# A change to a kernel

A Trainium2 kernel in raw Bass. Each change is traced through the code before it is run; then its result is given, and at the end why.

## The inputs

From the reference program:

~~~python
kernel_name = 'mk_gnn_resnorm_d1_gnn_r8_a9337d'
_drawn_inputs = setup_inputs
def setup_inputs(seed: int=0):
    np.random.seed(seed)
    _w = jnp.asarray
    def _rec_inputs():
        import jax
        import jax.numpy as jnp
        _gk = jax.random.key(seed)
        x = -0.000202 + 1 * jax.random.normal(jax.random.fold_in(_gk, 1), (12500, 64), jnp.float32)
        _s = jax.random.randint(jax.random.fold_in(_gk, 2), (100000,), 0, 12500, jnp.int32)
        _d = jax.random.randint(jax.random.fold_in(_gk, 3), (100000,), 0, 12500, jnp.int32)
        _loop = jnp.arange(12500, dtype=jnp.int32)
        src = jnp.concatenate([_s, _d, _loop])
        dst = jnp.concatenate([_d, _s, _loop])
        _o = jnp.argsort(dst, stable=True)
        src = src[_o]
        dst = dst[_o]
        edge_attr_16 = -5.3897e-05 + 0.999841 * jax.random.normal(jax.random.fold_in(_gk, 11), (212500, 16), jnp.float32)
        return (x, src, dst, edge_attr_16)
    x, src, dst, edge_attr_16 = _rec_inputs()
    def _L0_gnn_setup():
        import jax, jax.numpy as jnp
        import numpy as np
        N, E, D, ED, H, O = (12500, 200000, 64, 16, 64, 64)
        key = jax.random.key(seed)
        ks = jax.random.split(key, 8)
        fan_in = 2 * D + ED
        s = 1.0 / np.sqrt(fan_in)
        return {'x': jax.random.normal(ks[0], (N, D), dtype=jnp.float32), 'edge_attr': jax.random.normal(ks[1], (E, ED), dtype=jnp.float32), 'edge_index': jax.random.randint(ks[2], (2, E), 0, N, dtype=jnp.int32), 'W1': jax.random.normal(ks[3], (fan_in, H), dtype=jnp.float32) * s, 'b1': jnp.zeros((H,), dtype=jnp.float32), 'W2': jax.random.normal(ks[4], (2 * H + ED, H), dtype=jnp.float32) * s, 'b2': jnp.zeros((H,), dtype=jnp.float32), 'W3': jax.random.normal(ks[5], (2 * H + ED, O), dtype=jnp.float32) * s, 'b3': jnp.zeros((O,), dtype=jnp.float32)}
    _L0_gnn_all = _L0_gnn_setup()
    _L0_gnn_in = {k: v for k, v in _L0_gnn_all.items() if k in ('W1', 'b1', 'W2', 'b2', 'W3', 'b3')}
    del _L0_gnn_all
    return {'x': x, 'src': src, 'dst': dst, 'edge_attr_16': edge_attr_16, 'L0_gnn_W1': _L0_gnn_in['W1'], 'L0_gnn_b1': _L0_gnn_in['b1'], 'L0_gnn_W2': _L0_gnn_in['W2'], 'L0_gnn_b2': _L0_gnn_in['b2'], 'L0_gnn_W3': _L0_gnn_in['W3'], 'L0_gnn_b3': _L0_gnn_in['b3']}
def setup_inputs(seed=0):
    import zlib
    import numpy as np
    out = dict(_drawn_inputs(seed))
    spreads = {'L0_gnn_b1': (0.0, 0.1), 'L0_gnn_b2': (0.0, 0.577), 'L0_gnn_b3': (0.0, 0.8)}
    factors = {}
    for name, (base, spread) in spreads.items():
        noise = np.random.default_rng([zlib.crc32(name.encode()), seed]).standard_normal(out[name].shape)
        drawn = base * np.exp(spread * noise) if base else spread * noise
        out[name] = jnp.asarray(drawn.astype(out[name].dtype))
    for name, factor in factors.items():
        out[name] = (out[name] * factor).astype(out[name].dtype)
    return out
~~~

## The kernel

This version passes the check below. Parts that the changes do not touch are left out, as marked.

~~~python
import concourse.bass as bass
from concourse import mybir
from contextlib import ExitStack
def gnn_kernel(nc, x, src, dst, edge_attr, weights, out):
    fp32 = mybir.dt.float32
    bf16 = mybir.dt.bfloat16
    fp16 = mybir.dt.float16
    fp8 = mybir.dt.float8e4
    i32 = mybir.dt.int32
    u8 = mybir.dt.uint8
    ALU = mybir.AluOpType
    ACT = mybir.ActivationFunctionType
    X = mybir.AxisListType.X
    N, D = x.shape
    E, ED = edge_attr.shape
    P = nc.NUM_PARTITIONS
    LAYERS = len(weights)
    L = 125
    TILES = N // L
    T = 4
    B = T * L
    BATCHES = TILES // T
    W = 5
    CHUNKS = B // W
    ALL_CHUNKS = N // W
    KEYS = TILES * W
    COLS = KEYS + W
    assert TILES * L == N and CHUNKS == TILES and BATCHES * T == TILES
    FAR = 125
    DENSE = B - FAR
    NEAR = 5
    GW = DENSE // NEAR
    BUILDS = DENSE // W
    PIECES = 5
    SPAN = BATCHES // PIECES
    RUN = L // SPAN
    PIECE = BUILDS // RUN
    LISTS = PIECES * PIECE
    assert PIECES * SPAN == BATCHES and RUN * SPAN == L and PIECE * RUN == BUILDS
    COLUMNS = (TILES + 1) * DENSE
    BLOCK = -(-COLUMNS // 4) * 4
    PIECE_AT = [0, 16, 24, 32, 40]
    WORDS = TILES * DENSE // 2
    PAUSES = [0, 6, 12]
    QUARTERS = [0, 24, 50, 74, TILES]
    J = 11
    FJ = 18
    ROWS = [0, 112, L]
    PER_BATCH = NEAR + 1
    GROUPS = BATCHES * PER_BATCH
    GROUP_CHUNKS = GW // W
    GROUP = P * J
    FAR_GROUP = P * FJ
    STEPS = E // P
    TABLE = -(-(STEPS + 1) // 4) * 4
    TABLE_Q = TABLE // 4
    BANK = 512
    assert TABLE_Q <= BANK and COLS <= BANK and E % P and NEAR * GROUP_CHUNKS * W == DENSE
    PARTS = 3
    EXACT = 87.0
    ROUND = 12582912.0
    EPS = 1e-5
    DMA = 16
    LOWS = 5
    KEY_RING = 7
    RING = 4
    BUILD = 5
    AROWS = 3 * ED + 1
    OWN = D + AROWS
    UNIT = 10
    UNITS = TILES // UNIT
    SUM_AFTER = [1, 3, 4, 6, 8, 9]
    FIRST_MASK_AT = 5
    MASK_AT = [BUILDS * u // UNITS + 3 for u in SUM_AFTER[0:NEAR]]
    FAR_MASK_AT = [18, 42, 57]
    NODES_AT = [63, 66, 68, 70, 72]
    GATHERS = [FJ * k // NEAR for k in range(NEAR + 1)]
    FAR_PIECE = FJ // len(FAR_MASK_AT)
    assert FAR_PIECE * len(FAR_MASK_AT) == FJ
    assert BUILDS % LOWS == 0 and len(SUM_AFTER) == PER_BATCH and NODES_AT[-1] < BUILDS
    S = D + ED + 1
    rows_d = [nc.dram_tensor(f"rows_{n}", (BATCHES, L, T, D), fp32).ap() for n in range(1, LAYERS)]
    feats = [x] + [nc.dram_tensor(f"feats_{n}", (N, D), fp32).ap() for n in range(1, LAYERS)]
    counts = nc.dram_tensor("counts", (BATCHES, L, WORDS), bf16).ap()
    parts_d = [nc.dram_tensor(f"parts_{n}", (N, PARTS * D), bf16).ap() for n in range(LAYERS)]
    attr_sums = nc.dram_tensor("attr_sums", (BATCHES, AROWS, B), fp32).ap()
    starts_d = nc.dram_tensor("starts", (L * LISTS,), fp32).ap()
    far_starts_d = nc.dram_tensor("far_starts", (BATCHES,), fp32).ap()
    slow_acc = nc.dram_tensor("slow_acc", (N, S), fp32).ap()
    ctx = ExitStack()
    with ctx:
        def sb(name, shape, dt=fp32):
            return ctx.enter_context(nc.sbuf_tensor(name, shape, dt))
        def sem(name):
            return ctx.enter_context(nc.semaphore(name))
        parts_flat = sb("parts", [P, 2 * TILES * PARTS * D], bf16)
        parts = parts_flat[:, :].rearrange("p (k t a d) -> p k t a d", k=2, t=TILES, a=PARTS)
        blocks_flat = sb("blocks", [P, 2 * BLOCK], fp8)
        blocks = blocks_flat[:, :].rearrange("p (k c) -> p k c", k=2)[:, :, 0:COLUMNS].rearrange("p k (t s) -> p k t s", s=DENSE)
        block_words = blocks_flat[:, :].bitcast(bf16).rearrange("p (k c) -> p k c", k=2)
        block_codes = blocks_flat[:, :].bitcast(u8).rearrange("p (k c) -> p k c", k=2)[:, :, TILES * DENSE:COLUMNS]
        SLOT = T * PARTS * D
        second = parts_flat[:, TILES * PARTS * D:2 * TILES * PARTS * D]
        slots = second.bitcast(fp32).rearrange("p (b c) -> p b c", b=BATCHES)
        keys = slots[:, :, 0:BUILDS]
        lows = second.rearrange("p (b c) -> p b c", b=BATCHES)[:, :, 2 * BUILDS:3 * BUILDS]
        x_stage = slots[0:L, :, SLOT // 2 - T * D:SLOT // 2].rearrange("p b (t d) -> p b t d", d=D)
        assert 3 * BUILDS <= SLOT - 2 * T * D
        from_one = sb("from_one", [P, KEYS], fp16)
        ident = sb("ident", [P, P])
# ... lines 111 to 113 left out
        masks = sb("masks", [P, 2, J, GW], bf16)
        attr_stage = sb("attr_stage", [P, RING, FJ * ED])
        attr_parts = sb("attr_parts", [P, 2, FJ, AROWS + 1], bf16)
        dst_stage = sb("dst_stage", [P, RING, J], i32)
        group_start = sb("group_start", [1, GROUPS], i32)
        far_rows = sb("far_rows", [P, 2, FJ, PARTS * D], bf16)
# ... lines 120 to 147 left out
        def early(width, dt, rows=L):
            at = cursor[0]
            cursor[0] += width * 4
            assert cursor[0] <= 2 * BLOCK
            return blocks_flat[0:rows, at:at + width * 4].bitcast(dt)
# ... lines 153 to 170 left out
        ps = ctx.enter_context(nc.psum_tensor("ps", [P, 8, BANK], fp32))
        build = ps[:, 0:BUILD, :]
        def acc_ps(g, at=slice(0, DENSE)):
            return ps[:, 5 if g < BATCHES or g % 2 else 0, at]
# ... lines 175 to 180 left out
        def per_node(v):
            return v.rearrange("p (t a) -> p t a", a=1).to_broadcast([L, T, D])
# ... lines 183 to 208 left out
        attr_landed = [sem(f"attr_landed{s}") for s in range(RING)]
# ... lines 210 to 214 left out
        attr_split = sem("attr_split")
        attr_left = sem("attr_left")
        attr_summed = sem("attr_summed")
        far_summed = sem("far_summed")
        rested = sem("rested")
# ... lines 220 to 247 left out
        ALL = LAYERS * BATCHES
        LAST = (LAYERS - 1) * BATCHES
        def slow_buf(at, width, dt=fp32, rows=P):
            return blocks_flat[0:rows, at * 4:(at + width) * 4].bitcast(dt)
        ZERO = TILES * S
# ... lines 253 to 261 left out
        AT = ZERO + 3 * S + 2 * P + 3
# ... lines 263 to 277 left out
        TURNS = STEPS + 1
        LEFT_OVER = E - STEPS * P
# ... lines 280 to 300 left out
        slow_tile_seen = sem("slow_tile_seen")
        def slow_turns(engine, layer, turn):
            turn(0, layer * TURNS, P)
            with engine.Fori(1, STEPS) as i:
                turn(i, i + layer * TURNS, P)
            turn(STEPS, layer * TURNS + STEPS, LEFT_OVER)
        def slow_sp(sp):
            sp.wait_ge(slow_cleared, 1)
            for layer, (w, b) in enumerate(weights):
                if layer:
                    sp.wait_ge(slow_stored, (layer * TILES + 1) * DMA)
                sp.dma_start(slow_w[0:D + ED, :], w[D:2 * D + ED, :]).then_inc(slow_w_loaded, DMA)
                sp.dma_start(slow_w[D + ED:S, :], b.rearrange("(a d) -> a d", a=1)).then_inc(slow_w_loaded, DMA)
                sp.dma_start(slow_acc.rearrange("(p t) c -> p (t c)", p=L), slow_zero).then_inc(slow_zeroed, DMA)
                def turn(i, n, count):
                    if not isinstance(i, int) or i:
                        sp.wait_ge(slow_scattered[layer], i * DMA)
                    base = i * P
                    sp.dma_start(slow_src[0:count, :], src[bass.ds(base, count)].rearrange("(e a) -> e a", a=1)
                                 ).then_inc(slow_loaded[layer][0], DMA)
                    sp.dma_start(slow_dst[0:count, :], dst[bass.ds(base, count)].rearrange("(e a) -> e a", a=1)
                                 ).then_inc(slow_loaded[layer][1], DMA)
                    sp.dma_start(slow_rows[0:count, D:D + ED], edge_attr[bass.ds(base, count), :]
                                 ).then_inc(slow_loaded[layer][2], DMA)
# ... lines 325 to 335 left out
            sp.wait_ge(slow_stored, (LAYERS * TILES + 1) * DMA)
        def slow_pool(pool):
            for layer in range(LAYERS):
                pool.wait_ge(slow_zeroed, (layer + 1) * DMA)
                def turn(i, n, count):
                    for loaded in slow_loaded[layer]:
                        pool.wait_ge(loaded, (i + 1) * DMA)
                    pool.sem_inc(slow_seen, 1)
                    nc.gpsimd.indirect_dma_start(
                        slow_rows[0:count, 0:D], None, feats[layer],
                        bass.IndirectOffsetOnAxis(ap=slow_src[0:count, 0:1], axis=0)).then_inc(slow_gathered[layer], DMA)
                    nc.gpsimd.indirect_dma_start(
                        slow_old[0:count, :], None, slow_acc,
                        bass.IndirectOffsetOnAxis(ap=slow_dst[0:count, 0:1], axis=0)).then_inc(slow_gathered[layer], DMA)
                    pool.wait_ge(slow_new_ready, n + 1)
                    pool.sem_inc(slow_seen, 1)
                    nc.gpsimd.indirect_dma_start(
# ... lines 353 to 355 left out
        def slow_act(act):
            with act.Fori(0, TILES) as t:
                act.wait_ge(slow_var, t + 1)
                nc.scalar.activation(std[:, 0:1], var[:, 0:1], ACT.Sqrt, bias=eps[0:L, 0:1], scale=1.0 / D
                                     ).then_inc(slow_std, 1)
        def slow_dve(dve):
# ... lines 362 to 364 left out
            for layer in range(LAYERS):
                def turn(i, n, count):
                    dve.wait_ge(slow_loaded[layer][1], (i + 1) * DMA)
                    nc.vector.tensor_copy(slow_dst_f[0:count, :], slow_dst[0:count, :])
                    nc.vector.tensor_copy(slow_wide[0:count, :], slow_dst[0:count, 0:1].to_broadcast([count, P])
                                          ).then_inc(slow_dst_ready, 1)
                    dve.wait_ge(slow_turned, n + 1)
                    nc.vector.tensor_scalar(slow_same[0:count, 0:count], slow_turn_ps[0:count, 0:count],
                                            slow_dst_f[0:count, 0:1], None, ALU.is_equal).then_inc(slow_same_ready, 1)
                    dve.wait_ge(slow_total, n + 1)
                    dve.wait_ge(slow_gathered[layer], (i + 1) * (2 * DMA))
                    nc.vector.tensor_tensor(slow_new[0:count, :], slow_total_ps[0:count, :], slow_old[0:count, :], ALU.add
                                            ).then_inc(slow_new_ready, 1)
# ... lines 378 to 382 left out
                    def ordered_step(ins, k):
                        ins.then_inc(slow_step, 1)
                        dve.wait_ge(slow_step, t * per_tile + (before + k))
# ... lines 386 to 404 left out
        def slow_pe(pe):
            for layer in range(LAYERS):
                def turn(i, n, count):
                    pe.wait_ge(slow_dst_ready, n + 1)
                    nc.tensor.matmul(slow_turn_ps[:, 0:count], slow_wide[0:count, :], ident[0:count, 0:count],
                                     start=True, stop=True).then_inc(slow_turned, 1)
                    pe.wait_ge(slow_same_ready, n + 1)
                    pe.wait_ge(slow_gathered[layer], (i + 1) * (2 * DMA))
                    nc.tensor.matmul(slow_total_ps[0:count, :], slow_same[0:count, 0:count], slow_rows[0:count, :],
                                     start=True, stop=True).then_inc(slow_total, 1)
# ... lines 415 to 425 left out
        def load_h(engine, g):
            layer, b = divmod(g, BATCHES)
            if g >= 2:
                engine.wait_ge(turned, g - 1)
            if layer:
                engine.wait_ge(nodes_stored[(g - BATCHES) % 2], ((g - BATCHES) // 2 + 1) * 2 * DMA)
            table = rows_d[layer - 1][b, :, :, :] if layer else x[b * B:(b + 1) * B, :].rearrange("(t p) d -> p t d", p=L)
            for r in range(2):
                rows = slice(ROWS[r], ROWS[r + 1])
                engine.dma_start(h_rows[rows, g % 2, :, :], table[rows, :, :]).then_inc(h_loaded[g % 2], DMA)
        def load_attr(engine, g):
            b = g % BATCHES
            engine.wait_ge(attr_stored[b % 2], (b // 2 + 1) * DMA)
            if g < BATCHES + 2:
                engine.wait_ge(attr_stored[g % 2], ((g - 2) // 2 + 1) * DMA)
            engine.wait_ge(conv_ready, g - 1)
            engine.dma_start(own_sb[D:OWN, g % 2, :], attr_sums[b, :, :]).then_inc(attr_loaded[g % 2], DMA)
        def load_x(engine, g):
            b = g - LAST
            if b >= 2:
                engine.wait_ge(nodes_ready, g - 1)
            table = x[b * B:(b + 1) * B, :].rearrange("(t p) d -> p t d", p=L)
            for r in range(2):
                rows = slice(ROWS[r], ROWS[r + 1])
                engine.dma_start(x_rows[rows, g % 2, :, :], table[rows, :, :]).then_inc(x_loaded[g % 2], DMA)
        def store_nodes(engine, g):
            layer, b = divmod(g, BATCHES)
            if layer < LAYERS - 1:
                table = rows_d[layer][b, :, :, :]
            else:
                table = out[b * B:(b + 1) * B, :].rearrange("(t p) d -> p t d", p=L)
            engine.wait_ge(nodes_ready, g + 1)
            for r in range(2):
                rows = slice(ROWS[r], ROWS[r + 1])
                engine.dma_start(table[rows, :, :], node_rows[rows, g % 2, :, :]).then_inc(nodes_stored[g % 2], DMA)
        def store_attr(engine, b):
            engine.wait_ge(attr_kept, b + 1)
            engine.dma_start(attr_sums[b, :, :], own_sb[D:OWN, b % 2, :]).then_inc(attr_stored[b % 2], DMA)
        def store_parts(engine, g):
            layer, b = divmod(g, BATCHES)
            engine.wait_ge(parts_ready, g + 1)
            table = parts_d[layer + 1][b * B:(b + 1) * B, :].rearrange("(t p) c -> p t c", p=L)
            for r in range(2):
                rows = slice(ROWS[r], ROWS[r + 1])
                engine.dma_start(table[rows, :, :],
                                 parts[rows, (layer + 1) % 2, b * T:(b + 1) * T, :, :].rearrange("p t a d -> p t (a d)")
                                 ).then_inc(parts_stored[layer + 1], DMA)
        def start_of(engine, n):
            size = GROUP if n % PER_BATCH < NEAR else FAR_GROUP
            return engine.value_load(group_start[0:1, n:n + 1], min_val=0, max_val=E - size)
        def landed_of(n):
            return sum(2 if m % PER_BATCH < NEAR else 1 for m in range(n % RING, n + 1, RING)) * DMA
        def masked_of(n):
            return n // PER_BATCH * NEAR + min(n % PER_BATCH + 1, NEAR)
        def far_masked_of(g):
            return min(g + 1, BATCHES) * len(FAR_MASK_AT) + max(g + 1 - BATCHES, 0)
        def loads_of(g):
            return (g - BATCHES) // 2 + 1
        block = ctx.enter_context(nc.Block())
        @block.sync
        def _(sp):
# ... lines 487 to 494 left out
            for n, (w, b) in enumerate(weights):
# ... lines 496 to 499 left out
                for part in range(PARTS):
                    sp.dma_start(w_own[n][D + part * ED:D + (part + 1) * ED, :], w[2 * D:2 * D + ED, :]).then_inc(w_loaded, DMA)
            def load_block(g, q):
                b = g % BATCHES
# ... lines 504 to 536 left out
            def load_group(n):
                s = n % RING
                if n >= RING:
                    sp.wait_ge(attr_split, (n - RING + 1) * PARTS)
                    sp.wait_ge(masked, masked_of(n - RING))
                start = start_of(sp, n)
                b, k = divmod(n, PER_BATCH)
                size, js = (GROUP, J) if k < NEAR else (FAR_GROUP, FJ)
                sp.dma_start(attr_stage[:, s, 0:js * ED], edge_attr[bass.ds(start, size), :].rearrange("(p j) c -> p (j c)", j=js)
                             ).then_inc(attr_landed[s], DMA)
                if k < NEAR:
                    sp.dma_start(dst_stage[:, s, :], dst[bass.ds(start, size)].rearrange("(p j) -> p j", j=js)
                                 ).then_inc(attr_landed[s], DMA)
            def load_far(b):
                start = start_of(sp, b * PER_BATCH + NEAR)
                sp.dma_start(far_src[:, b, :], src[bass.ds(start, FAR_GROUP)].rearrange("(p j) -> p j", j=FJ)
                             ).then_inc(far_src_loaded[b % 2], DMA)
                sp.dma_start(far_dst[:, b, :], dst[bass.ds(start, FAR_GROUP)].rearrange("(p j) -> p j", j=FJ)
                             ).then_inc(far_dst_loaded[b % 2], DMA)
# ... lines 556 to 589 left out
        def _(pool):
# ... lines 591 to 596 left out
            nc.gpsimd.iota(from_one[:, :], pattern=[[1, KEYS]], base=1, channel_multiplier=0,
                           allow_small_or_imprecise_dtypes=True).then_inc(consts_ready, 1)
            nc.gpsimd.memset(ident[:, :], 0.0).then_inc(consts_ready, 1)
            pool.wait_ge(consts_ready, 5)
            nc.gpsimd.affine_select(out=ident[:, :], in_=ident[:, :], compare_op=ALU.not_equal, fill=1.0,
                                    base=0, pattern=[[-1, P]], channel_multiplier=1).then_inc(consts_ready, 1)
            def one_by_one(edges):
                return edges.rearrange("(e a) -> e a", a=1)
            def gather_window(edges, into, k, rows, landed):
                nc.gpsimd.indirect_dma_start(
                    into[0:rows, k, :], None, one_by_one(edges),
                    bass.IndirectOffsetOnAxis(ap=base_ints[0:rows, k:k + 1], axis=0)).then_inc(landed, DMA)
            for i in range(PIECES):
                pool.wait_ge(bases_ready, i + 1)
                for k in range(i * PIECE, (i + 1) * PIECE):
                    gather_window(dst, dst_w, k, L, dst_landed[i])
                for k in range(i * PIECE, (i + 1) * PIECE):
                    gather_window(src, src_w, k, L, src_landed[i])
            gather_window(dst, dst_w, LISTS, BATCHES, far_window_landed)
            def gather_rows(g, j):
                layer = g // BATCHES
                if j == 0:
                    if layer == 0:
                        pool.wait_ge(far_src_loaded[g % 2], (g // 2 + 1) * DMA)
                    if g % BATCHES <= 1:
                        pool.wait_ge(parts_stored[layer], (2 * BATCHES if layer else 2) * DMA)
                    if g >= 2:
                        pool.wait_ge(far_summed, g - 1)
                nc.gpsimd.indirect_dma_start(
                    far_rows[:, g % 2, j, :], None, parts_d[layer],
                    bass.IndirectOffsetOnAxis(ap=far_src[:, g % BATCHES, j:j + 1], axis=0)).then_inc(far_landed[g % 2], DMA)
            rests = [0]
            def rest():
                nc.gpsimd.tensor_scalar(attr_stage[:, 3, 0:256], attr_stage[:, 1, 0:256], 1.0, None, ALU.mult
                                        ).then_inc(rested, 1)
                rests[0] += 1
                pool.wait_ge(rested, rests[0])
            def gather_batch(g):
                for j in range(FJ):
                    if j in PAUSES:
                        rest()
                    gather_rows(g, j)
            def split_attr(n):
                s, turn = n % RING, n % 2
                pool.wait_ge(attr_landed[s], landed_of(n))
                if n >= 2:
                    pool.wait_ge(attr_summed, n - 1)
                js = J if n % PER_BATCH < NEAR else FJ
                values = attr_stage[:, s, 0:js * ED].rearrange("p (j c) -> p j c", c=ED)
                into = [attr_parts[:, turn, 0:js, part * ED:(part + 1) * ED] for part in range(PARTS)]
                nc.gpsimd.tensor_copy(into[0], values).then_inc(attr_split, 1)
                pool.wait_ge(attr_split, n * PARTS + 1)
                nc.gpsimd.tensor_tensor(values, values, into[0], ALU.subtract).then_inc(attr_left, 1)
                pool.wait_ge(attr_left, n + 1)
                nc.gpsimd.tensor_copy(into[1], values).then_inc(attr_split, 1)
                pool.wait_ge(attr_split, n * PARTS + 2)
                nc.gpsimd.tensor_tensor(into[2], values, into[1], ALU.subtract).then_inc(attr_split, 1)
            for g in range(BATCHES):
                for k in range(PER_BATCH):
                    split_attr(g * PER_BATCH + k)
                    if k < NEAR:
                        for j in range(GATHERS[k], GATHERS[k + 1]):
                            gather_rows(g, j)
            for g in range(BATCHES, ALL):
                if g % BATCHES == 0:
                    gather_batch(g)
                if (g + 1) % BATCHES:
                    gather_batch(g + 1)
            pool.wait_ge(bad_ready, 1)
            worse = pool.value_load(bad[0:1, 0:1], min_val=0, max_val=1)
            with pool.If(worse > 0):
                slow_pool(pool)
        @block.scalar
        def _(act):
            act.wait_ge(table_spread, 1)
            nc.scalar.copy(table_rows.rearrange("p (q c) -> p q c", q=4), table_ps).then_inc(table_kept, 1)
            def x_part(part):
                return parts[0:L, 0, :, part, :].rearrange("p (b t) d -> p b t d", t=T)
            def keep_keys(i):
                for which, into in enumerate((keys, lows)):
                    act.wait_ge(keys_turned, 2 * i + which + 1)
                    nc.scalar.copy(into[:, i * SPAN:(i + 1) * SPAN, :].rearrange("p b (l r) -> p l b r", r=RUN),
                                   ps[:, 6 + which, 0:PIECE * L].rearrange("p (l b r) -> p l b r", l=PIECE, b=SPAN)
                                   ).then_inc(keys_kept, 1)
            keep_keys(0)
            act.wait_ge(x_staged, T * DMA)
            nc.scalar.copy(x_part(0), x_stage).then_inc(x_hi, 1)
            def keep_counts(b, n):
                c = b * BUILDS + n
                if n == 0 and b == 1:
                    act.wait_ge(starts_stored, 2 * DMA)
                if n == 0 and b >= 2:
                    act.wait_ge(counts_stored[b % 2], b // 2 * 2 * DMA)
                    act.wait_ge(applied, b - 1)
                    act.wait_ge(often_seen, b - 1)
                act.wait_ge(built, c + 1)
                nc.scalar.activation(blocks[0:L, b % 2, :, n * W:(n + 1) * W],
                                     build[0:L, c % BUILD, 0:COLS].rearrange("p (t w) -> p t w", w=W), ACT.Copy,
                                     saturate=True).then_inc(kept, 1)
            def store_counts(b):
                act.wait_ge(kept, (b + 1) * BUILDS)
                for r in range(2):
                    rows = slice(ROWS[r], ROWS[r + 1])
                    act.dma_start(counts[b, rows, :], block_words[rows, b % 2, 0:WORDS]
                                 ).then_inc(counts_stored[b % 2], DMA)
            def scale_rows(b):
                act.wait_ge(h_loaded[b % 2], (b // 2 + 1) * 2 * DMA)
                act.wait_ge(deg_kept, b + 1)
                for t in range(T):
                    n = b * T + t
                    last = nc.scalar.mul(h_rows[:, b % 2, t, :], h_rows[:, b % 2, t, :], deg[:, n:n + 1])
                last.then_inc(rows_scaled, 1)
            def make_rows(g):
                act.wait_ge(conv_taken, g + 1)
                if g >= 2:
                    act.wait_ge(nodes_stored[g % 2], g // 2 * 2 * DMA)
                for t in range(T):
                    n = g % BATCHES * T + t
                    last = nc.scalar.activation(node_rows[:, g % 2, t, :], z[:, t, :], ACT.Relu, scale=deg[:, n:n + 1])
                last.then_inc(nodes_ready, 1)
# ... lines 717 to 763 left out
        def _(dve):
            steps = [0]
            def ordered(ins):
                ins.then_inc(dve_step, 1)
                steps[0] += 1
                dve.wait_ge(dve_step, steps[0])
# ... lines 770 to 785 left out
            def find_bases(lists, rows):
                for k in lists:
                    last = nc.vector.tensor_scalar(below[0:rows, :], table_rows[0:rows, :], first_node[0:rows, k:k + 1], 0.0,
                                                   ALU.is_lt, ALU.add, accum_out=coarse[0:rows, k:k + 1])
                    ordered(last)
                at = coarse[0:rows, lists[0]:lists[-1] + 1]
                ordered(nc.vector.tensor_scalar(at, at, float(P), float(-P), ALU.mult, ALU.add))
                ordered(nc.vector.tensor_scalar(at, at, 0.0, float(E - 2 * P), ALU.max, ALU.min))
                return nc.vector.tensor_copy(base_ints[0:rows, lists[0]:lists[-1] + 1], at)
            def piece_bases(i):
                find_bases(range(i * PIECE, (i + 1) * PIECE), L).then_inc(bases_ready, 1)
            def firsts(rows, lists, width):
                return first_node[0:rows, lists].rearrange("p (k a) -> p k a", a=1).to_broadcast([rows, lists.stop - lists.start, width])
            def find_starts(rows, lists):
                mask = reached[0:rows, 0:lists.stop - lists.start, :]
                ordered(nc.vector.tensor_tensor(mask, dst_w[0:rows, lists, :], firsts(rows, lists, 2 * P), ALU.is_ge))
                ordered(nc.vector.tensor_reduce(rest_of[0:rows, lists], mask, axis=X, op=ALU.add))
# ... lines 803 to 825 left out
            def give_starts():
                lists = slice(LISTS, LISTS + 1)
                dve.wait_ge(far_window_landed, DMA)
                find_starts(BATCHES, lists)
                ordered(nc.vector.scalar_tensor_tensor(out=starts[:, 0:LISTS], in0=coarse[:, 0:LISTS], scalar=float(2 * P),
                                                       in1=rest_of[:, 0:LISTS], op0=ALU.add, op1=ALU.subtract))
                nc.vector.scalar_tensor_tensor(out=starts[0:BATCHES, lists], in0=coarse[0:BATCHES, lists], scalar=float(2 * P),
                                               in1=rest_of[0:BATCHES, lists], op0=ALU.add, op1=ALU.subtract
                                               ).then_inc(starts_ready, 1)
            def place_groups():
                dve.wait_ge(start_row_loaded, PER_BATCH * DMA)
                ordered(nc.vector.tensor_tensor(group_len, start_row[:, 1:GROUPS + 1], start_row[:, 0:GROUPS], ALU.subtract))
                far_len = group_len.rearrange("a (b k) -> a b k", k=PER_BATCH)[:, :, NEAR:PER_BATCH]
                far_start = start_row[:, 0:GROUPS].rearrange("a (b k) -> a b k", k=PER_BATCH)[:, :, NEAR:PER_BATCH]
                ordered(nc.vector.tensor_scalar(far_len, far_len, float(GROUP - FAR_GROUP), None, ALU.add))
                ordered(nc.vector.tensor_reduce(flags[:, 2:3], group_len, axis=X, op=ALU.max))
                ordered(nc.vector.tensor_scalar(far_start, far_start, float(E - FAR_GROUP), None, ALU.min))
                nc.vector.tensor_scalar(group_start[:, :], start_row[:, 0:GROUPS], float(E - GROUP), None, ALU.min
                                        ).then_inc(group_start_ready, 1)
                nc.vector.tensor_scalar(flags[:, 2:3], flags[:, 2:3], float(GROUP) + 0.5, None, ALU.is_ge)
            def x_part(part):
                return parts[0:L, 0, :, part, :].rearrange("p (b t) d -> p b t d", t=T)
            def set_up(n):
                if n == 0:
                    piece_bases(3)
                elif n == 1:
                    dve.wait_ge(x_hi, 1)
                    nc.vector.tensor_tensor(x_stage, x_stage, x_part(0), ALU.subtract).then_inc(x_left, 1)
                elif n == 4:
                    find_bases([LISTS], BATCHES)
                    ordered(nc.vector.engine_nop())
                    piece_bases(4)
                elif n == 10:
                    dve.wait_ge(x_mid, 1)
                    nc.vector.tensor_tensor(x_part(2), x_stage, x_part(1), ALU.subtract).then_inc(x_split, 1)
                elif n in PIECE_AT:
                    sort_out(PIECE_AT.index(n))
                elif n == PIECE_AT[-1] + 1:
                    give_starts()
                elif n == 60:
                    place_groups()
            for i in range(3):
                piece_bases(i)
            sort_out(0)
            def make_low(b, n):
                m = (b * BUILDS + n) // LOWS
                if n == 0 and b % SPAN == 0:
                    dve.wait_ge(keys_kept, 2 * (b // SPAN + 1))
                if m >= 2:
                    dve.wait_ge(built, (m - 1) * LOWS)
                nc.vector.tensor_tensor(
                    is_low[:, m % 2, :, :],
                    from_one[:, 0:L].rearrange("p (a l) -> p a l", a=1).to_broadcast([P, LOWS, L]),
                    lows[:, b, n:n + LOWS].rearrange("p (c a) -> p c a", a=1).to_broadcast([P, LOWS, L]),
                    ALU.is_equal)
            def make_key(b, n):
                c = b * BUILDS + n
                if c >= KEY_RING:
                    dve.wait_ge(built, c - KEY_RING + 1)
                nc.vector.tensor_scalar(is_key[:, c % KEY_RING, 0:KEYS], from_one[:, :], keys[:, b, n:n + 1],
                                        None, ALU.is_equal).then_inc(keyed, 1)
            def make_mask(b, k):
                n = b * PER_BATCH + k
                if n >= 2:
                    dve.wait_ge(attr_summed, n - 1)
                dve.wait_ge(attr_landed[n % RING], landed_of(n))
                nc.vector.scalar_tensor_tensor(
                    out=masks[:, n % 2, :, :],
                    in0=dst_stage[:, n % RING, :].rearrange("p (j a) -> p j a", a=1).to_broadcast([P, J, GW]),
                    scalar=float(b * B + k * GW - 1),
                    in1=from_one[:, 0:GW].rearrange("p (a n) -> p a n", a=1).to_broadcast([P, J, GW]),
                    op0=ALU.subtract, op1=ALU.is_equal).then_inc(masked, 1)
            def make_far_masks(g, js=slice(0, FJ)):
                b = g % BATCHES
                if js.start == 0:
                    if g < BATCHES:
                        dve.wait_ge(far_dst_loaded[g % 2], (g // 2 + 1) * DMA)
                    if g >= 2:
                        dve.wait_ge(far_summed, g - 1)
                shape = [P, js.stop - js.start, FAR]
                nc.vector.scalar_tensor_tensor(
                    out=far_masks[:, g % 2, js, :],
                    in0=far_dst[:, b, js].rearrange("p (j a) -> p j a", a=1).to_broadcast(shape),
                    scalar=float(b * B + DENSE - 1),
                    in1=from_one[:, 0:FAR].rearrange("p (a n) -> p a n", a=1).to_broadcast(shape),
                    op0=ALU.subtract, op1=ALU.is_equal, saturate=False).then_inc(far_masked, 1)
            def keep_acc(g):
                dve.wait_ge(far_summed, g + 1)
                if g:
                    dve.wait_ge(conv_ready, g)
                nc.vector.tensor_copy(acc_sb, acc_ps(g, slice(0, B))).then_inc(acc_kept, 1)
            def keep_attr(b):
                dve.wait_ge(attr_summed, (b + 1) * PER_BATCH)
                if b >= 2:
                    dve.wait_ge(attr_stored[b % 2], b // 2 * DMA)
                nc.vector.tensor_copy(own_sb[D:OWN, b % 2, :], attr_ps).then_inc(attr_kept, 1)
            def keep_deg(b):
                dve.wait_ge(deg_turned, b + 1)
                nc.vector.tensor_copy(deg[:, b * T:(b + 1) * T], deg_ps).then_inc(deg_kept, 1)
            def keep_h(g):
                dve.wait_ge(turned, g + 1)
                nc.vector.tensor_copy(own_sb[0:D, g % 2, :], turn_ps).then_inc(h_kept, 1)
            def look(b):
                dve.wait_ge(kept, (b + 1) * BUILDS)
                nc.vector.tensor_reduce(often[:, b:b + 1], block_codes[0:L, b % 2, :], axis=X, op=ALU.max
                                        ).then_inc(often_seen, 1)
            def high_of(b):
                return [parts[0:L, 1, b * T:(b + 1) * T, k, :] for k in range(PARTS)]
            def step(ins):
                ins.then_inc(dve_step, 1)
                steps[0] += 1
            def take_nodes(g):
                dve.wait_ge(conv_ready, g + 1)
                if g:
                    dve.wait_ge(parts_ready, g)
                    dve.wait_ge(nodes_ready, g)
                nc.vector.tensor_copy(z[:, :, :], z_ps).then_inc(conv_taken, 1)
            def node_highs(g):
                dve.wait_ge(conv_taken, g + 1)
                step(nc.vector.tensor_scalar(high_of(g)[0], z[:, :, :], 0.0, None, ALU.max))
            def node_rests(g):
                dve.wait_ge(dve_step, steps[0])
                step(nc.vector.scalar_tensor_tensor(out=left[:, :, :], in0=z[:, :, :], scalar=0.0, in1=high_of(g)[0],
                                                    op0=ALU.max, op1=ALU.subtract))
            def node_mids(g):
                dve.wait_ge(dve_step, steps[0])
                step(nc.vector.tensor_copy(high_of(g)[1], left[:, :, :]))
            def node_lows(g):
                dve.wait_ge(dve_step, steps[0])
                nc.vector.tensor_tensor(high_of(g)[2], left[:, :, :], high_of(g)[1], ALU.subtract).then_inc(parts_ready, 1)
            def make_nodes(g):
                layer, b = divmod(g, BATCHES)
                dve.wait_ge(conv_ready, g + 1)
                if g:
                    dve.wait_ge(*((parts_ready, g) if g <= LAST else (nodes_ready, g)))
                if 1 <= g <= LAST:
                    dve.wait_ge(nodes_ready, g)
                nc.vector.tensor_copy(z[:, :, :], z_ps).then_inc(conv_taken, 1)
                dve.wait_ge(conv_taken, g + 1)
                if layer < LAYERS - 1:
                    to = [parts[0:L, (layer + 1) % 2, b * T:(b + 1) * T, k, :] for k in range(PARTS)]
                    ordered(nc.vector.tensor_scalar(to[0], z[:, :, :], 0.0, None, ALU.max))
                    ordered(nc.vector.scalar_tensor_tensor(out=left[:, :, :], in0=z[:, :, :], scalar=0.0, in1=to[0],
                                                           op0=ALU.max, op1=ALU.subtract))
                    ordered(nc.vector.tensor_copy(to[1], left[:, :, :]))
                    nc.vector.tensor_tensor(to[2], left[:, :, :], to[1], ALU.subtract).then_inc(parts_ready, 1)
                    return
                n = g - LAST
                dve.wait_ge(x_loaded[g % 2], (n // 2 + 1) * 2 * DMA)
# ... lines 975 to 984 left out
                                        ).then_inc(nodes_ready, 1)
            def find_bad():
                ordered(nc.vector.tensor_reduce(flag_rows[:, 1:2], deg[:, :], axis=X, op=ALU.add))
                nc.vector.tensor_reduce(flag_rows[:, 3:4], deg[:, :].rearrange("p (b t) -> p b t", t=T)[:, :, T - 1], axis=X, op=ALU.add)
                ordered(nc.vector.tensor_reduce(flag_rows[:, 4:5], found_of[:, :], axis=X, op=ALU.add))
                ordered(nc.vector.tensor_tensor(flag_rows[:, 5:6], flag_rows[:, 1:2], flag_rows[:, 3:4], ALU.subtract))
                nc.vector.tensor_tensor(flag_rows[:, 2:3], flag_rows[:, 5:6], flag_rows[:, 4:5], ALU.subtract)
                nc.vector.tensor_reduce(flag_rows[:, 0:1], often[:, :], axis=X, op=ALU.max).then_inc(flags_ready, 1)
                dve.wait_ge(flags_turned, 1)
                nc.vector.tensor_reduce(flags[:, 0:1], flag_ps[:, 0:L], axis=X, op=ALU.max)
                nc.vector.tensor_scalar(flags[:, 1:2], flag_ps[:, L:L + 1], float(E) - 0.5, None, ALU.is_lt)
                ordered(nc.vector.tensor_scalar(flags[:, 3:4], flag_ps[:, L + 1:L + 2], 0.5, None, ALU.is_ge))
                ordered(nc.vector.tensor_scalar(flags[:, 0:1], flags[:, 0:1], EXACT + 0.5, None, ALU.is_ge))
                ordered(nc.vector.tensor_reduce(flags[:, 4:5], flags[:, 0:4], axis=X, op=ALU.max))
                nc.vector.tensor_copy(bad[:, :], flags[:, 4:5]).then_inc(bad_ready, 1)
            for g in range(-1, BATCHES):
                for n in range(BUILDS):
                    if g == -1:
                        set_up(n)
                    if g + 1 < BATCHES:
                        if n % LOWS == 0:
                            make_low(g + 1, n)
                        make_key(g + 1, n)
                    if g >= 0:
                        if n == FIRST_MASK_AT:
                            make_mask(g, 0)
                            look(g)
                        elif n in MASK_AT[1:NEAR]:
                            make_mask(g, MASK_AT.index(n))
                        elif n in FAR_MASK_AT:
                            piece = FAR_MASK_AT.index(n)
                            make_far_masks(g, slice(piece * FAR_PIECE, (piece + 1) * FAR_PIECE))
                    if g >= 1:
                        if n == FIRST_MASK_AT:
                            keep_acc(g - 1)
                        elif n == 7:
                            keep_attr(g - 1)
                        elif n == 12:
                            keep_deg(g - 1)
                        elif n == 32:
                            keep_h(g - 1)
                        elif n == NODES_AT[0]:
                            take_nodes(g - 1)
                        elif n == NODES_AT[1]:
                            node_highs(g - 1)
                        elif n == NODES_AT[2]:
                            node_rests(g - 1)
                        elif n == NODES_AT[3]:
                            node_mids(g - 1)
                        elif n == NODES_AT[4]:
                            node_lows(g - 1)
            keep_attr(BATCHES - 1)
# ... lines 1037 to 1052 left out
        def _(pe):
# ... lines 1054 to 1059 left out
            def turn_keys(i):
                pe.wait_ge(keys_made, i + 1)
                if i:
                    pe.wait_ge(keys_kept, 2 * i)
                lists = slice(i * PIECE, (i + 1) * PIECE)
                for which, of in enumerate((dst_w, src_w)):
                    made = of[:, lists, P:2 * P].bitcast(fp32)
                    for l in range(PIECE):
                        last = nc.tensor.transpose(ps[:, 6 + which, l * L:(l + 1) * L], made[:, l, :], ident[0:L, 0:L])
                    last.then_inc(keys_turned, 1)
            turn_keys(0)
            pe.wait_ge(w_loaded, (4 + PARTS) * LAYERS * DMA)
            def build_chunk(b, n):
                c = b * BUILDS + n
                pe.wait_ge(keyed, c + 1)
                if c >= BUILD:
                    pe.wait_ge(kept, c - BUILD + 1)
                else:
                    pe.wait_ge(table_kept, 1)
                nc.tensor.matmul(build[0:L, c % BUILD, 0:COLS], is_low[:, c // LOWS % 2, c % LOWS, :],
                                 is_key[:, c % KEY_RING, 0:COLS], start=True, stop=True).then_inc(built, 1)
            def apply_wide(g, t):
                layer, b = divmod(g, BATCHES)
                if t == 0:
                    if layer == 0:
                        pe.wait_ge(kept, (b + 1) * BUILDS)
                        if b == 0:
                            pe.wait_ge(x_split, 1)
# ... lines 1088 to 1090 left out
                    if g >= 1:
                        pe.wait_ge(acc_kept, g if g <= BATCHES else g - 1)
                if layer and b == 0 and t == TILES - T:
                    pe.wait_ge(parts_ready, g)
                if layer and t in QUARTERS:
                    pe.wait_ge(block_loaded[g % 2][QUARTERS.index(t)], loads_of(g) * 2 * DMA)
                nc.tensor.matmul(acc_ps(g), parts[0:L, layer % 2, t, 0:2, :].rearrange("p k d -> p (k d)"),
                                 blocks[0:L, g % 2, t, :], start=(t == 0), stop=False)
            def apply_narrow(g, tiles):
                layer = g // BATCHES
                for t in tiles:
                    side = t % 2 * D
                    last = nc.tensor.matmul(acc_ps(g)[side:side + D, :], parts[0:L, layer % 2, t, 2, :],
                                            blocks[0:L, g % 2, t, :], start=False, stop=(t >= TILES - 2))
                return last
            def sum_attr(b, k):
                group = b * PER_BATCH + k
                if k < NEAR:
                    pe.wait_ge(masked, b * NEAR + k + 1)
                else:
                    pe.wait_ge(far_masked, far_masked_of(b))
                pe.wait_ge(attr_split, (group + 1) * PARTS)
                if k == 0 and b:
                    pe.wait_ge(attr_kept, b)
# ... lines 1115 to 1118 left out
                for j in range(js):
                    last = nc.tensor.matmul(attr_ps[:, at], attr_parts[:, group % 2, j, 0:AROWS], mask[:, j, :],
                                            start=(j == 0), stop=(j == js - 1))
                last.then_inc(attr_summed, 1)
            def sum_far(g):
                at = slice(DENSE, B)
                pe.wait_ge(far_masked, far_masked_of(g))
                pe.wait_ge(far_landed[g % 2], (g // 2 + 1) * FJ * DMA)
                for j in range(FJ):
                    nc.tensor.matmul(acc_ps(g, at), far_rows[:, g % 2, j, 0:2 * D], far_masks[:, g % 2, j, :],
                                     start=(j == 0), stop=False)
                for j in range(FJ):
                    side = j % 2 * D
                    last = nc.tensor.matmul(acc_ps(g, at)[side:side + D, :], far_rows[:, g % 2, j, 2 * D:3 * D],
                                            far_masks[:, g % 2, j, :], start=False, stop=(j >= FJ - 2))
                last.then_inc(far_summed, 1)
            def turn_deg(b):
                pe.wait_ge(attr_kept, b + 1)
                if b:
                    pe.wait_ge(deg_kept, b)
                for t in range(T):
                    last = nc.tensor.matmul(deg_ps[:, t:t + 1], own_sb[D:OWN, b % 2, t * L:(t + 1) * L],
                                            ident[D:OWN, OWN - 1:OWN], start=True, stop=True)
                last.then_inc(deg_turned, 1)
            def turn_h(g):
                pe.wait_ge(h_loaded[g % 2], (g // 2 + 1) * 2 * DMA)
                if g < BATCHES:
                    pe.wait_ge(rows_scaled, g + 1)
                if g:
                    pe.wait_ge(conv_taken, g)
                for t in range(T):
                    last = nc.tensor.transpose(turn_ps[:, t * L:(t + 1) * L], h_rows[:, g % 2, t, :], ident[0:L, 0:L])
                last.then_inc(turned, 1)
# ... lines 1152 to 1243 left out
_INS = ["x", "src", "dst", "edge_attr_16", "L0_gnn_W1", "L0_gnn_b1", "L0_gnn_W2", "L0_gnn_b2",
        "L0_gnn_W3", "L0_gnn_b3"]
def kernel(**inputs):
# ... lines 1247 to 1252 left out
    for name in _INS:
        a = _np.ascontiguousarray(inputs[name])
        arrays[f"in_{name}"] = a
        aps[name] = nc.dram_tensor(f"in_{name}", a.shape, _mybir.dt.from_np(a.dtype), kind="ExternalInput").ap()
    out = nc.dram_tensor("out_0", inputs["x"].shape, _mybir.dt.float32, kind="ExternalOutput").ap()
# ... lines 1258 to 1262 left out
~~~

## The check

Each version is built for the chip and then run in the instruction-level simulator with its race detector on. The run must end, and the outputs must be finite and agree with the reference within bounds. A version can fail by a data race, a semaphore race, a deadlock, NaN or inf, wrong values, a read of memory that it has not written, or a refusal by the build. The simulator fills memory that was never written with NaN and refuses most reads of bytes that still belong to an earlier tile.

## Change 1, to the kernel above

~~~diff
--- before.py
+++ after.py
@@ -71,10 +71,10 @@
     UNITS = TILES // UNIT
     SUM_AFTER = [1, 3, 4, 6, 8, 9]
     FIRST_MASK_AT = 5
-    MASK_AT = [BUILDS * u // UNITS + 3 for u in SUM_AFTER[0:NEAR]]
-    FAR_MASK_AT = [18, 42, 57]
+    MASK_AT = [FIRST_MASK_AT, 19, 28, 42, 54]
+    FAR_MASK_AT = [9, 30, 51]
+    SPLIT_AT = [1, 13, 22, 36, 45, 58]
     NODES_AT = [63, 66, 68, 70, 72]
-    GATHERS = [FJ * k // NEAR for k in range(NEAR + 1)]
     FAR_PIECE = FJ // len(FAR_MASK_AT)
     assert FAR_PIECE * len(FAR_MASK_AT) == FJ
     assert BUILDS % LOWS == 0 and len(SUM_AFTER) == PER_BATCH and NODES_AT[-1] < BUILDS
@@ -636,27 +636,9 @@
                     if j in PAUSES:
                         rest()
                     gather_rows(g, j)
-            def split_attr(n):
-                s, turn = n % RING, n % 2
-                pool.wait_ge(attr_landed[s], landed_of(n))
-                if n >= 2:
-                    pool.wait_ge(attr_summed, n - 1)
-                js = J if n % PER_BATCH < NEAR else FJ
-                values = attr_stage[:, s, 0:js * ED].rearrange("p (j c) -> p j c", c=ED)
-                into = [attr_parts[:, turn, 0:js, part * ED:(part + 1) * ED] for part in range(PARTS)]
-                nc.gpsimd.tensor_copy(into[0], values).then_inc(attr_split, 1)
-                pool.wait_ge(attr_split, n * PARTS + 1)
-                nc.gpsimd.tensor_tensor(values, values, into[0], ALU.subtract).then_inc(attr_left, 1)
-                pool.wait_ge(attr_left, n + 1)
-                nc.gpsimd.tensor_copy(into[1], values).then_inc(attr_split, 1)
-                pool.wait_ge(attr_split, n * PARTS + 2)
-                nc.gpsimd.tensor_tensor(into[2], values, into[1], ALU.subtract).then_inc(attr_split, 1)
             for g in range(BATCHES):
-                for k in range(PER_BATCH):
-                    split_attr(g * PER_BATCH + k)
-                    if k < NEAR:
-                        for j in range(GATHERS[k], GATHERS[k + 1]):
-                            gather_rows(g, j)
+                for j in range(FJ):
+                    gather_rows(g, j)
             for g in range(BATCHES, ALL):
                 if g % BATCHES == 0:
                     gather_batch(g)
@@ -884,6 +866,27 @@
                     dve.wait_ge(built, c - KEY_RING + 1)
                 nc.vector.tensor_scalar(is_key[:, c % KEY_RING, 0:KEYS], from_one[:, :], keys[:, b, n:n + 1],
                                         None, ALU.is_equal).then_inc(keyed, 1)
+            def split_high(n):
+                s = n % RING
+                dve.wait_ge(attr_landed[s], landed_of(n))
+                if n >= 2:
+                    dve.wait_ge(attr_summed, n - 1)
+                nc.vector.tensor_copy(attr_part(n, 0), attr_values(n)).then_inc(attr_split, 1)
+            def split_left(n):
+                dve.wait_ge(attr_split, n * PARTS + 1)
+                nc.vector.tensor_tensor(attr_values(n), attr_values(n), attr_part(n, 0), ALU.subtract).then_inc(attr_left, 1)
+            def split_mid(n):
+                dve.wait_ge(attr_left, n + 1)
+                nc.vector.tensor_copy(attr_part(n, 1), attr_values(n)).then_inc(attr_split, 1)
+            def split_low(n):
+                dve.wait_ge(attr_split, n * PARTS + 2)
+                nc.vector.tensor_tensor(attr_part(n, 2), attr_values(n), attr_part(n, 1), ALU.subtract).then_inc(attr_split, 1)
+            def attr_values(n):
+                js = J if n % PER_BATCH < NEAR else FJ
+                return attr_stage[:, n % RING, 0:js * ED].rearrange("p (j c) -> p j c", c=ED)
+            def attr_part(n, part):
+                js = J if n % PER_BATCH < NEAR else FJ
+                return attr_parts[:, n % 2, 0:js, part * ED:(part + 1) * ED]
             def make_mask(b, k):
                 n = b * PER_BATCH + k
                 if n >= 2:
@@ -1006,6 +1009,14 @@
                             make_low(g + 1, n)
                         make_key(g + 1, n)
                     if g >= 0:
+                        if n in SPLIT_AT:
+                            split_high(g * PER_BATCH + SPLIT_AT.index(n))
+                        elif n - 1 in SPLIT_AT:
+                            split_left(g * PER_BATCH + SPLIT_AT.index(n - 1))
+                        elif n - 2 in SPLIT_AT:
+                            split_mid(g * PER_BATCH + SPLIT_AT.index(n - 2))
+                        elif n - 3 in SPLIT_AT:
+                            split_low(g * PER_BATCH + SPLIT_AT.index(n - 3))
                         if n == FIRST_MASK_AT:
                             make_mask(g, 0)
                             look(g)
~~~

### Trace

1. The diff in order.
 - Constants: MASK_AT becomes [5, 19, 28, 42, 54], FAR_MASK_AT becomes [9, 30, 51], SPLIT_AT = [1, 13, 22, 36, 45, 58] is new, and GATHERS is dropped.
 - Pool: `split_attr` is removed, with its waits on attr_landed, attr_summed, attr_split and attr_left. The layer-0 loop now only calls `gather_rows`.
 - Vector: split_high, split_left, split_mid, split_low, attr_values and attr_part are added. They touch attr_stage slot n % 4, attr_parts slot n % 2, and semaphores attr_split and attr_left.
 - Vector loop: each split stage is called at slots SPLIT_AT+0 to +3 when g >= 0.

2. Names and slots. GATHERS had its only printed use in the removed loop. `attr_values` and `attr_part` are defined after split_high but before the main loop calls it, so the closures resolve. The stages sit at 1-4, 13-16, 22-25, 36-39, 45-48 and 58-61. They are disjoint, so the elif chain drops none. FAR_PIECE is still 18 / 3 = 6. BUILDS = 375 / 5 = 75, so every slot is reached.

3. Operand legality. The four instructions are tensor_copy and tensor_tensor on SBUF, fp32 and bf16, over all 128 partitions. Every operand starts at partition 0, so the two SBUF inputs of the subtract share a quadrant, and the Trainium skill's hang between Vector instructions does not apply. The in-place subtract has output equal to its first input, element for element, and tensor_tensor has no two-port mode. Nothing illegal appears.

4. Is each split ordered on Vector itself? For n = 0: split_high takes attr_split to 1; split_left waits for 0*3+1 = 1 and takes attr_left to 1; split_mid waits attr_left 1 and takes attr_split to 2; split_low waits 2 and takes it to 3. For n = 74 the waits are 223, 75 and 224. Each read-after-write has a completion wait, and one engine makes all the increments. `sum_attr` waits (group+1)*PARTS, which is 3 for group 0. Those semaphores are consistent.

5. Is reuse of attr_parts and attr_stage closed between the new splits and their ordinary users? split_high waits `attr_summed` >= n-1, so group n-2, the last reader of attr_parts slot n % 2, has finished. The SP load of group n waits `attr_split` >= (n-3)*3 and `masked`, so group n-4 has been fully split before slot n % 4 is overwritten. attr_landed is awaited before the first read. These pairs hold.

6. Could the waits close a cycle? Groups are summed after units 1, 3, 4, 6, 8, 9 of 7.5 builds each, so, reading a unit at its end, near builds 15, 30, 37, 52, 67 and 75; the exact interleave is left out. The splits finish at slots 4, 16, 25, 39, 48, 61 and the masks at 5, 19, 28, 42, 54, then the last far piece at 51, all before those builds. In the other direction, split_high at slot 22 needs group 0 summed, at 36 group 1, at 45 group 2, at 58 group 3, and at slots 1 and 13 the previous batch's groups 4 and 5. Each such sum needs no key later than the slot the Vector engine has reached. If sums come at the unit's start instead (7, 22, 30, 45, 60, 67), the old masks ran up to three slots later than that and the key ring of 7 absorbed it; the new ones are earlier. No cycle shows in the printed lines.

7. Far masks. Slot 9 of batch g waits `far_summed` >= g-1, while `keep_acc(g - 1)` at slot 5 already waited for far_summed >= g. far_masks slot g % 2 was last read by batch g-2. Closed.

8. Which other Pool code relied on the removed block? `rest()` contains `nc.gpsimd.tensor_scalar(attr_stage[:, 3, 0:256], attr_stage[:, 1, 0:256], 1.0, None, ALU.mult)`. It writes ring slot 3 and reads ring slot 1, the very buffers the splits use. What holds it back until the attribute groups are done? Before the change, Pool had itself waited for and issued the splits of all 150 groups, 0 to 149, before it reached `gather_batch(25)`.

9. Running Pool now near the end of layer 0. For g = 24, `gather_rows(24, 0)` waits far_src_loaded[0] >= 13*16 = 208 and far_summed >= 23. g % BATCHES is 24, so there is no parts_stored wait. The other 17 gathers have no wait at all, and an indirect DMA is only issued there. Next comes g = 25: `gather_batch(25)` has j = 0 in PAUSES, so `rest()` runs first, and only afterwards does `gather_rows(25, 0)` wait for parts_stored[1] and far_summed >= 24. The first rest is therefore held by far_summed 23, that is batch 22 summed, and by the batch-24 source list.

10. What shares those bytes? Batch 24 has groups 144 to 149. Group 147 uses slot 147 % 4 = 3 and group 149 uses slot 149 % 4 = 1; group 145 uses slot 1 too. A near group fills J*ED = 176 columns and a far one 288, so rest's 0:256 overlaps both. On Vector, split_left(147) reads and rewrites slot 3 at g = 24, n = 37, and split_left(149) rewrites slot 1 at n = 59. On SP, the load of 147 writes slot 3.

11. Does any unseen SP order save it? load_far(24)'s place on SP is left out. Even placed last, after all loads, SP would have waited only for the splits of groups up to 145, since load_group(149) waits attr_split >= 438 = 146*3. Groups 147 and 149 are awaited by no later load. far_summed >= 23 concerns batch 22, earlier still. Hence nothing printed orders Pool's write of slot 3 against split_high(147) and split_left(147), or its read of slot 1 against split_left(149). The engines share no queue, and the Trainium skill says engines synchronize only through semaphores.

12. Is it only the first rest? The second, at j = 6, follows gather_rows(25, 0), which waited parts_stored[1] >= 50*16 = 800, all batches of layer 0 stored; that comes after their splits. Later rests are covered likewise. One unordered rest remains.

13. Gathers running ahead. far_rows slot g % 2 is guarded by far_summed >= g-1, and far_src by far_src_loaded. Removing the splits there exposes nothing more.

14. Weighing. The split chain, its ring reuse and the new slots hold. The unordered access is the first rest of layer 1 against the last splits and loads of layer 0, missing on every schedule. It could also corrupt group 147's values, but the race detector should report the access itself first. Forecast: a data race on attr_stage.

Verdict before the run: it fails with a data race (chance of passing: 6 in 100).

### Result

The version failed with a data race.

~~~text
RaceCondition: Single-core race (core 0)
READ(attr_stage) without proper synchronization with prior op WRITE(attr_stage) that updates attr_landed1 to 976, but this READ only waited on attr_landed1 >= 960. The prior op is SDMA packets on HWDGE queue of SP (qSPDynamicHW) engines 0,1,2,3,4,5,6,7,8,9,10,11,12,13,14,15 (#514 on engine 0).
Prior Instruction I-3359 :  SP DMACopy out=[dt.float32@attr_stage_set+288:[[1152, 128], [1, 176]], R64[SP_bcreg0_lo:SP_bcreg0_hi]] in=[dt.float32@in_edge_attr_16_set:R[SP_tmp_3357][[176, 128], [1, 176]], R64[SP_bcreg0_lo:SP_bcreg0_hi]] queue=qSPDynamicHW mode=Copy oob_is_err=True cce_op=AluOpType.bypass single_packet=False ant_dge_precooked=True  update:S[attr_landed1]+=16
Current Instruction I-5971 :  PL TensorScalarPtr out=[dt.float32@attr_stage_set+864:[[1152, 128], [1, 256]]] in=[dt.float32@attr_stage_set+288:[[1152, 128], [1, 256]], 1] op0=AluOpType.mult reverse0=False op1=AluOpType.bypass reverse1=False apply_transpose=False is_tensor_scalar_addr=False is_scalar_tensor_tensor=False is_tensor_tensor_scan=False negate_second_output=False  update:S[rested]++1
~~~

## Trying a fix

Steps 8 to 11 found this fault. I-5971 is the first `rest()`; its slot 1 read is unordered with group 145's attribute load, I-3359, which takes attr_landed1 to 976. Pool needs one wait for all GROUPS * PARTS = 450 splits before layer 1, covering both slots.

~~~diff
--- before.py
+++ after.py
@@ -640,4 +640,5 @@
                 for j in range(FJ):
                     gather_rows(g, j)
+            pool.wait_ge(attr_split, GROUPS * PARTS)
             for g in range(BATCHES, ALL):
                 if g % BATCHES == 0:
~~~

Vector reaches attr_split 450 only after awaiting every load and finishing its own accesses to slots 1 and 3, so every rest follows them. No cycle is added: batch 24's gathers are issued before the wait, and the last splits need only sums through group 147. The remaining risk is another order that Pool's removed waits supplied in left-out code, though layer 0 ran to its end without such a report. Chance of passing: 88 in 100.

The patched version passed the check.

The pass confirms in the simulator that the wait closes the race and adds no deadlock; the patched version was not run on a chip. It cures the fault. It gives up only the first `rest()` running ahead of the last splits, and the wait could also stand inside `rest()`. The forecast's "layer 0 ran to its end" has no support: the failing run was stopped at the first `rest()`, which does not wait for the last splits of batch 24, and the report shows nothing of slot 1 later than group 145's attribute load. Its remark on left-out code was a guess.

## Why change 1 failed

The rule is in the code: before `rest()` runs, it must be ordered after every layer-0 write of `attr_stage` slot 1, which it reads, and after every layer-0 read and write of slot 3, which it writes. In the passing kernel its own `split_attr` calls, for every group of layer 0, gave that order.

A chip can be harmed (not run). The reported read alone feeds a scratch copy, but the same instruction writes slot 3, where it can replace attributes not yet split. Whether values go wrong depends on timing.

The trace in hindsight. The forecast before the failing run was right. Steps 8 to 11 decided it, and they hold. The pair reported is another one, beside those that step 11 lists; step 10 had named group 145 as a user of slot 1. Step 6 rested on the left-out order of sums; step 11 did not need the left-out place of `load_far`, since it allowed for the latest one. The patched version's pass settles, for the simulator, the doubts of deadlock and of the new split chain.

To carry over. When work moves from one engine to another, list the waits that leave with it, and check every later instruction on the old engine that touches the same buffer, including filler such as `rest()` whose result nobody uses.
